# A change to a kernel

A Trainium2 kernel in raw Bass. Each change is traced through the code before it is run; then its result is given, and at the end why.

## The inputs

From the reference program:

~~~python
kernel_name = 'mk_vit_tower_cls_d1_tok_img1024_r4_31c033'
~~~

The reference program's inputs, by name, type and shape:

~~~text
x: float32 [64, 3, 96, 96]
cls_tok: float32 [1, 1, 256]
L0_tok_W: float32 [256, 768]
L0_tok_b: float32 [256]
L0_tok_pos_embd: float32 [1, 36, 256]
L0_attn_Wq: float32 [256, 256]
L0_attn_Wk: float32 [256, 256]
L0_attn_Wv: float32 [256, 256]
L0_attn_Wo: float32 [256, 256]
L0_ffn_gate_w: float32 [16, 256]
L0_ffn_gate_bias: float32 [16]
L0_ffn_w1: float32 [16, 128, 256]
L0_ffn_w2: float32 [16, 256, 128]
L0_ffn_w3: float32 [16, 128, 256]
L0_ffn_ws1: float32 [128, 256]
L0_ffn_ws2: float32 [256, 128]
L0_ffn_ws3: float32 [128, 256]
~~~

## The kernel

This version passes the check below.

~~~python
from contextlib import ExitStack
import numpy as np
import concourse.bass as bass
from concourse import mybir
ALU = mybir.AluOpType
ACT = mybir.ActivationFunctionType
AX = mybir.AxisListType
F32 = mybir.dt.float32
F32R = mybir.dt.float32r
BF16 = mybir.dt.bfloat16
P = 128
B, N, D = 64, 37, 256
HEADS, HD = 16, 16
PC = 6
E, TOPK = 16, 4
GROUPS, TOPG = 4, 2
ITERS = 8
IMGS = B // ITERS
TOK = IMGS * N
TILES = -(-TOK // P)
ROWS = [min(P, TOK - P * t) for t in range(TILES)]
PAIRS = IMGS // 2
HG = 8
NE = E + 1
EPS = 1e-5
NEG = -1e30
SPAN = 64 + N
FILL = {"next": 1, "norm1": 1, "v": 1, "att0a": 1, "att0b": 1, "att1a": 1, "att1b": 1, "att2a": 1, "att2b": 1,
        "att3a": 1, "att3b": 1, "att4a": 1, "att4b": 1, "wo": 1, "norm2": 1, "turn2": 1,
        "route0": 1, "route1": 1, "route2": 1}
assert sum(FILL.values()) == NE + 2
SPLIT = {"turn1": (0, 1, 2), "v": (3,), "att0a": (4,), "att0b": (5,), "att1a": (6,), "att1b": (7, 8), "att2a": (9,),
         "att2b": (10, 11), "att3a": (12,), "att3b": (13, 14), "att4a": (15,), "att4b": (16,)}
assert sum(SPLIT.values(), ()) == tuple(range(NE))
def build(nc, xT, wpT, pos, bias, wqkvo, gateT, gbias, wexp, ident, causal, hmask, vmask, below, out, comb_dram):
    with ExitStack() as ctx:
        def sb(name, shape, dt=F32):
            return ctx.enter_context(nc.sbuf_tensor(name, shape, dt))
        wp_s = sb("wp_s", [P, PC, D])
        tab = sb("tab", [P, TILES, D])
        w_s = sb("w_s", [P, 4, 2, D])
        gate_s = sb("gate_s", [P, 2, E])
        gb_s = sb("gb_s", [P, TILES, E])
        wexp_h = sb("wexp_h", [P, NE, 6, P], F32R)
        wexp_l = sb("wexp_l", [P, NE, 6, P], F32R)
        id_s = sb("id_s", [P, P])
        idb_s = sb("idb_s", [P, SPAN], BF16)
        causal_s = sb("causal_s", [P, HG, N], BF16)
        hmask_s = sb("hmask_s", [P, HG])
        vmask_s = sb("vmask_s", [2 * N, 2])
        below_s = sb("below_s", [P, E, E])
        half_s = sb("half_s", [P, 1])
        eps_s = sb("eps_s", [P, 1])
        shared_s = sb("shared_s", [P, 1])
        x_s = sb("x_s", [P, PC, TOK])
        h_nat = sb("h_nat", [P, TILES, D])
        xn = sb("xn", [P, TILES, D])
        h2 = sb("h2", [P, TILES, D])
        hnT = h2[:].rearrange("p t d -> p (t d)")[:, 0:2 * TOK].rearrange("p (c t) -> p c t", c=2)
        turn = sb("turn", [P, 4 * TOK])
        tT = turn[:, 0:2 * TOK].rearrange("p (c t) -> p c t", c=2)
        v_sb = turn[0:2 * N, 0:PAIRS * D].rearrange("p (m d) -> p m d", d=D)
        st = sb("st", [P, 2, TILES, 6])
        mv = sb("mv", [P, 2, TILES, 2])
        ve = sb("ve", [P, 2, TILES])
        rstd = sb("rstd", [P, 2, TILES])
        qT = sb("qT", [P, 2, IMGS, N])
        kT = sb("kT", [P, 2, IMGS, N])
        oT = qT[:].rearrange("p g m t -> p g (m t)")
        work = sb("work", [P, 4 * HG * N + 2 * HEADS * N])
        bdk = work[:, 0:4 * HG * N].rearrange("p (g m n) -> p g m n", g=2, m=2)
        ex = work[:, 4 * HG * N:].rearrange("p (b h k) -> p b h k", b=2, h=HEADS)
        ecmp = work[:, 0:2 * TILES * E * E].rearrange("p (s t e f) -> p s t e f", s=2, t=TILES, e=E)
        causal_f = work[:, 0:HG * N].rearrange("p (h k) -> p h k", h=HG)
        tmp = sb("tmp", [P, 12 * P])
        th, s1, us, gs = (tmp[:, TOK * n:TOK * n + TOK] for n in range(4))
        bdv = sb("bdv", [2 * N, IMGS, D])
        nmax = sb("nmax", [P, 2, HEADS])
        rsum = sb("rsum", [P, 2, HEADS])
        rinv = sb("rinv", [P, 2, HEADS])
        ptT = sb("ptT", [2 * N, 8, 2, N])
        lg = sb("lg", [P, TILES, E])
        lg1 = sb("lg1", [P, TILES, E])
        sc = sb("sc", [P, TILES, E])
        biased = sb("biased", [P, TILES, E])
        gmax = sb("gmax", [P, TILES, GROUPS])
        gcmp = sb("gcmp", [P, 2, TILES, GROUPS, GROUPS])
        grank = sb("grank", [P, TILES, GROUPS])
        keep = sb("keep", [P, TILES, GROUPS])
        kneg = sb("kneg", [P, TILES, GROUPS])
        sm = sb("sm", [P, TILES, E])
        rank = sb("rank", [P, TILES, E])
        comb = sb("comb", [P, TILES, E])
        combT = sb("combT", [E, TOK])
        x_h = sb("x_h", [P, 2, 2, TOK], F32R)
        x_l = sb("x_l", [P, 2, 2, TOK], F32R)
        h2T = sb("h2T", [P, 2, 2, TOK])
        cb = sb("cb", [P, 2, 2, TOK])
        raw = [a.rearrange("p (c q) -> p c q", c=6) for a in
               (tmp[:, 0:6 * P], tmp[:, 6 * P:12 * P], cb[:].rearrange("p b e t -> p (b e t)")[:, 0:6 * P],
                h2T[:].rearrange("p b c t -> p (b c t)")[:, 0:6 * P])]
        SLOTS = len(raw)
        g_h = sb("g_h", [P, 2, TOK], F32R)
        g_l = sb("g_l", [P, 2, TOK], F32R)
        yo = sb("yo", [P, 2, TOK])
        front = [ctx.enter_context(nc.psum_tensor(f"front{b}", [P, 512], F32)) for b in range(4)]
        ps_h1, ps_h3, ps_y0, ps_y1 = (ctx.enter_context(nc.psum_tensor(n, [P, 512], F32))
                                      for n in ("ps_h1", "ps_h3", "ps_y0", "ps_y1"))
        names = """x_in w_in raw_in0 raw_in1 raw_in2 raw_in3 raw_h raw_l0 raw_l1 tab_sum init
        banks_zero wp_in table_in v_ok v_in patched h_ok h_stat h_agg h_var h_rstd xn_ok xT_ps hnT_ok qk_ps qk_ok v_ps bdv_ok
        bdk0 bdk1 s_ps s_max s_sub s_exp s_sum s_inv s_norm pt_ps pt_ok o_ps o_ok
        wo_ps h2_ok h2_stat h2_agg h2_var h2_rstd x2_ok t2_ps t2_ok xh_ok xl_ok lg_ps lg_exp
        route_step comb_ok ct_ps ct_ok cb_stored cb_in0 cb_in1
        h1_ps h3_ps th_ok s1_ok u_ok y_out g_ok gh_ok gl_ok y_ps yo_ok stored""".split()
        S = {n: ctx.enter_context(nc.semaphore(n)) for n in names}
        block = ctx.enter_context(nc.Block())
        TABLE_LOADS = 3
        CONST_LOADS = 7
        INITS = 6
        ROUTE_STEPS = 18
        PATCH_BANKS = (2, 3, 0)
        def tile(t):
            return slice(P * t, P * t + ROWS[t])
        def parity(buf, i):
            return buf[:, bass.ds(i % 2, 1)].rearrange("p b c t -> p (b c) t")
        def passes(slot):
            before = 0
            for name, n in FILL.items():
                if name == slot:
                    return range(before - 1, before - 1 + n)
                before += n
            return range(0)
        @block.sync
        def _(sp):
            sp.dma_start(wp_s[:], wpT).then_inc(S["wp_in"], 16)
            for dst, src in ((tab[:], pos), (h2[:], bias), (id_s[:], ident)):
                sp.dma_start(dst, src).then_inc(S["table_in"], 16)
            for dst, src in ((w_s[:], wqkvo), (causal_f, causal), (hmask_s[:], hmask), (vmask_s[:], vmask), (gate_s[:], gateT),
                             (gb_s[:], gbias), (below_s[:], below)):
                sp.dma_start(dst, src).then_inc(S["w_in"], 16)
            def load_experts(es):
                for e in es:
                    if e >= SLOTS:
                        sp.wait_ge(S[f"raw_l{e % 2}"], (e - SLOTS) // 2 + 1)
                    sp.dma_start(raw[e % SLOTS], wexp[:, e]).then_inc(S[f"raw_in{e % SLOTS}"], 16)
            def values(i):
                sp.wait_ge(S["v_ok"], (i + 1) * PAIRS)
                for r in range(2):
                    for im in range(2):
                        sp.dma_start(bdv[N * r:N * r + N].rearrange("t (p m) d -> t p m d", m=2)[:, :, im],
                                     v_sb[N * im:N * im + N]).then_inc(S["v_in"], 16)
            def next_images(i):
                sp.wait_ge(S["patched"], (i + 1) * TILES)
                sp.dma_start(x_s[:], xT[bass.ds(i + 1, 1)].rearrange("i p c t -> p (i c) t")) \
                    .then_inc(S["x_in"], 16)
            def weights_rows(i, first):
                sp.wait_ge(S["ct_ok"], i + 1)
                sp.dma_start(comb_dram[bass.ds(i, 1)].rearrange("i e t -> (i e) t"), combT[:]) \
                    .then_inc(S["cb_stored"], 16)
                if not first:
                    sp.wait_ge(S["yo_ok"], i)
                    sp.dma_start(out[:, :, bass.ds((i - 1) * TOK, TOK)], yo[:]).then_inc(S["stored"], 16)
                sp.wait_ge(S["cb_stored"], (i + 1) * 16)
            def spread(i, q, first):
                if q >= 2:
                    sp.wait_ge(S["g_ok"], i * NE + 2 * q - 1)
                elif not first:
                    sp.wait_ge(S["g_ok"], (i - 1) * NE + NE - 2 + 2 * q)
                src = comb_dram[bass.ds(i, 1), 2 * q:2 * q + 2].rearrange("i e t -> i (e t)")
                sp.dma_start(cb[:, q % 2].rearrange("p e t -> p (e t)"), src.to_broadcast([P, 2 * TOK])) \
                    .then_inc(S[f"cb_in{q % 2}"], 16)
            def iteration(i, first, more):
                weights_rows(i, first)
                for q in range(2):
                    spread(i, q, first)
                values(i + 1)
                if more:
                    next_images(i + 1)
                for q in range(2, E // 2):
                    spread(i, q, first)
            sp.sem_inc(S["stored"], 16)
            load_experts(range(SLOTS + 2))
            values(0)
            load_experts(range(SLOTS + 2, NE))
            next_images(0)
            for odd in range(2):
                sp.wait_ge(S[f"raw_l{odd}"], (NE + 1 - odd) // 2)
            iteration(0, True, True)
            with sp.Fori(1, ITERS - 2) as i:
                iteration(i, False, True)
            iteration(ITERS - 2, False, False)
            weights_rows(ITERS - 1, False)
            for q in range(E // 2):
                spread(ITERS - 1, q, False)
            for slot in range(2):
                sp.wait_ge(S[f"cb_in{slot}"], 16 * ITERS * E // 4)
            sp.wait_ge(S["yo_ok"], ITERS)
            sp.dma_start(out[:, :, (ITERS - 1) * TOK:ITERS * TOK], yo[:]).then_inc(S["stored"], 16)
            sp.wait_ge(S["stored"], 16 * (ITERS + 1))
        @block.gpsimd
        def _(pool):
            pool.memset(half_s[:], -0.5).then_inc(S["init"], 1)
            pool.memset(eps_s[:], EPS).then_inc(S["init"], 1)
            pool.memset(shared_s[:], 0.5).then_inc(S["init"], 1)
            pool.wait_ge(S["init"], INITS)
            pool.wait_ge(S["w_in"], 16 * CONST_LOADS)
            def weigh(j, k):
                pool.wait_ge(S["u_ok"], j * NE + k + 1)
                if k >= 1:
                    q = (k - 1) // 2
                    pool.wait_ge(S[f"cb_in{q % 2}"], 16 * (j * (E // 4) + q // 2 + 1))
                if k >= 1:
                    pool.wait_ge(S["gl_ok"], j * NE + k)
                weights = cb[:, (k - 1) // 2 % 2, (k - 1) % 2] if k else shared_s[:].to_broadcast([P, TOK])
                pool.tensor_tensor(gs, us, weights, ALU.mult).then_inc(S["g_ok"], 1)
            def experts(j, slot):
                if j is None:
                    for e in SPLIT.get(slot, ()):
                        if e % 2 == 0:
                            pool.wait_ge(S["raw_h"], e + 1)
                            pool.tensor_tensor(wexp_l[:, e], raw[e % SLOTS], wexp_h[:, e].bitcast(F32),
                                               ALU.subtract).then_inc(S["raw_l0"], 1)
                else:
                    for k in passes(slot):
                        if k + 1 < NE:
                            weigh(j, k + 1)
                    if slot == "route2":
                        pool.wait_ge(S["y_out"], j + 1)
                        pool.tensor_tensor(yo[:], yo[:], parity(h2T, j), ALU.add).then_inc(S["yo_ok"], 1)
            def rstds(i, which, tiles, agg, var, done):
                for t in tiles:
                    r = ROWS[t]
                    pool.wait_ge(S[agg], i * TILES + t + 1)
                    pool.tensor_tensor(ve[0:r, which, t:t + 1], mv[0:r, which, t, 1:2], eps_s[0:r],
                                       ALU.add).then_inc(S[var], 1)
                    pool.wait_ge(S[var], i * TILES + t + 1)
                    pool.tensor_tensor(rstd[0:r, which, t:t + 1], ve[0:r, which, t:t + 1], half_s[0:r],
                                       ALU.pow).then_inc(S[done], 1)
            def iteration(i, j, more):
                for slot in ("norm1", "turn1"):
                    experts(j, slot)
                def heads_apart(p):
                    if p == 0:
                        pool.wait_ge(S["qk_ok"], i * 4 + 4)
                    else:
                        pool.wait_ge(S["s_ps"], i * PAIRS + p)
                    pool.tensor_tensor(
                        bdk[:, 1].rearrange("p m (h k) -> p m h k", h=HG),
                        kT[:, 1, 2 * p:2 * p + 2, None, :].to_broadcast([P, 2, HG, N]),
                        hmask_s[:, None, :, None].to_broadcast([P, 2, HG, N]),
                        ALU.mult).then_inc(S["bdk1"], 1)
                heads_apart(0)
                experts(j, "v")
                for p in range(PAIRS + 1):
                    if p + 1 < PAIRS:
                        heads_apart(p + 1)
                    experts(j, f"att{p}a")
                    if p < PAIRS:
                        pool.wait_ge(S["s_inv"], i * PAIRS + p + 1)
                        pool.tensor_tensor(ex[0:SPAN, p % 2], ex[0:SPAN, p % 2],
                                           rinv[0:SPAN, p % 2, :, None].to_broadcast([SPAN, HEADS, N]),
                                           ALU.mult).then_inc(S["s_norm"], 1)
                    experts(j, f"att{p}b")
                experts(j, "wo")
                rstds(i, 1, range(TILES), "h2_agg", "h2_var", "h2_rstd")
                for slot in ("norm2", "turn2", "route0", "route1"):
                    experts(j, slot)
                if more:
                    rstds(i + 1, 0, range(2), "h_agg", "h_var", "h_rstd")
                experts(j, "route2")
                experts(i, "next")
                if more:
                    rstds(i + 1, 0, range(2, TILES), "h_agg", "h_var", "h_rstd")
            rstds(0, 0, range(TILES), "h_agg", "h_var", "h_rstd")
            iteration(0, None, True)
            with pool.Fori(1, ITERS - 1) as i:
                iteration(i, i - 1, True)
            iteration(ITERS - 1, ITERS - 2, False)
            for slot in list(FILL)[1:]:
                experts(ITERS - 1, slot)
        @block.scalar
        def _(act):
            act.dma_start(x_s[:], xT[0]).then_inc(S["x_in"], 16)
            def experts(j, slot):
                if j is None:
                    for e in SPLIT.get(slot, ()):
                        act.wait_ge(S[f"raw_in{e % SLOTS}"], 16 * (e // SLOTS + 1))
                        act.activation(wexp_h[:, e], raw[e % SLOTS], ACT.Copy).then_inc(S["raw_h"], 1)
                else:
                    for k in passes(slot):
                        if k + 1 < NE:
                            act.wait_ge(S["h1_ps"], j * NE + k + 2)
                            if k >= 0:
                                act.wait_ge(S["s1_ok"], j * NE + k + 1)
                            act.activation(th, ps_h1[:, 0:TOK], ACT.Tanh, scale=0.5).then_inc(S["th_ok"], 1)
                        if 0 <= k < NE:
                            act.wait_ge(S["g_ok"], j * NE + k + 1)
                            if k >= 2:
                                act.wait_ge(S["y_ps"], j * NE + k - 1)
                            act.activation(g_h[:, k % 2], gs, ACT.Copy).then_inc(S["gh_ok"], 1)
                    if slot == "route2":
                        act.wait_ge(S["y_ps"], (j + 1) * NE)
                        act.wait_ge(S["stored"], 16 * (j + 1))
                        act.activation(yo[:, 0], ps_y0[:, 0:TOK], ACT.Copy)
                        act.activation(yo[:, 1], ps_y1[:, 0:TOK], ACT.Copy).then_inc(S["y_out"], 1)
            def iteration(i, j):
                experts(j, "norm1")
                for t in range(TILES):
                    act.wait_ge(S["xT_ps"], i * TILES + t + 1)
                    act.activation(hnT[:, :, tile(t)],
                                   front[2 + t % 2][:, 0:2 * P].rearrange("p (c t) -> p c t", c=2)[:, :, 0:ROWS[t]],
                                   ACT.Copy).then_inc(S["hnT_ok"], 1)
                experts(j, "turn1")
                for n in range(4):
                    g, is_k = divmod(n, 2)
                    act.wait_ge(S["qk_ps"], i * 4 + n + 1)
                    act.activation((kT if is_k else qT)[:, g], front[n][:, 0:TOK].rearrange("p (m t) -> p m t", t=N),
                                   ACT.Copy, scale=1.0 if is_k else HD ** -0.5).then_inc(S["qk_ok"], 1)
                for p in range(PAIRS):
                    act.wait_ge(S["v_ps"], i * PAIRS + p + 1)
                    act.activation(v_sb[:, p], front[p][0:2 * N, 0:D], ACT.Copy).then_inc(S["v_ok"], 1)
                experts(j, "v")
                for p in range(PAIRS + 1):
                    experts(j, f"att{p}a")
                    if p < PAIRS:
                        act.wait_ge(S["s_sub"], i * PAIRS + p + 1)
                        act.activation(ex[0:SPAN, p % 2], ex[0:SPAN, p % 2], ACT.Exp).then_inc(S["s_exp"], 1)
                    if p >= 1:
                        q = p - 1
                        for hf in range(2):
                            act.wait_ge(S["pt_ps"], (i * PAIRS + q) * 2 + hf + 1)
                            act.activation(
                                ptT[:, 4 * hf:4 * hf + 4],
                                front[2 + hf][0:2 * N, :].rearrange("p (c m t) -> p c m t", c=4, m=2)[:, :, :, 0:N],
                                ACT.Copy).then_inc(S["pt_ok"], 1)
                    if p < PAIRS:
                        act.wait_ge(S["v_in"], (i + 1) * 64)
                        for odd in range(2):
                            vals = bdv[:, 2 * p:2 * p + 2].rearrange("t m (g o d) -> t (m g) o d", o=2, d=HD)[:, :, odd]
                            act.activation(vals, vals, ACT.Copy, scale=vmask_s[:, odd:odd + 1]).then_inc(S["bdv_ok"], 1)
                    experts(j, f"att{p}b")
                experts(j, "wo")
                experts(j, "norm2")
                if j is None:
                    act.wait_ge(S["raw_l1"], NE // 2)
                for t in range(TILES):
                    act.wait_ge(S["t2_ps"], i * TILES + t + 1)
                    turned = front[2 + t % 2][:].rearrange("p (c t) -> p c t", c=4)[:, :, 0:ROWS[t]]
                    act.activation(tT[:, :, tile(t)], turned[:, 2:4], ACT.Copy).then_inc(S["t2_ok"], 1)
                    act.activation(parity(h2T, i)[:, :, tile(t)], turned[:, 0:2], ACT.Copy).then_inc(S["t2_ok"], 1)
                act.wait_ge(S["w_in"], 16 * CONST_LOADS)
                act.wait_ge(S["t2_ok"], (i + 1) * TILES * 2)
                act.activation(parity(x_h, i), tT, ACT.Copy).then_inc(S["xh_ok"], 1)
                experts(j, "turn2")
                act.wait_ge(S["lg_ps"], i + 1)
                act.activation(lg[:], front[0][:, 0:TILES * E].rearrange("p (t e) -> p t e", e=E), ACT.Exp,
                               scale=-1.0).then_inc(S["lg_exp"], 1)
                for slot in ("route0", "route1", "route2"):
                    experts(j, slot)
                experts(i, "next")
                act.wait_ge(S["ct_ps"], i + 1)
                act.activation(combT[:], front[1][0:E, 0:TOK], ACT.Copy).then_inc(S["ct_ok"], 1)
            iteration(0, None)
            with act.Fori(1, ITERS) as i:
                iteration(i, i - 1)
            for slot in list(FILL)[1:]:
                experts(ITERS - 1, slot)
        @block.vector
        def _(dve):
            for b in front:
                dve.memset(b[:], 0.0).then_inc(S["banks_zero"], 1)
            dve.memset(xn[:], 0.0).then_inc(S["init"], 1)
            dve.wait_ge(S["table_in"], 16 * TABLE_LOADS)
            dve.tensor_tensor(tab[:], tab[:], h2[:], ALU.add).then_inc(S["tab_sum"], 1)
            dve.wait_ge(S["w_in"], 16 * CONST_LOADS)
            dve.tensor_copy(idb_s[:], id_s[:, 0:SPAN]).then_inc(S["init"], 1)
            dve.tensor_copy(causal_s[:], causal_f).then_inc(S["init"], 1)
            dve.wait_ge(S["tab_sum"], 1)
            def experts(j, slot):
                if j is None:
                    for e in SPLIT.get(slot, ()):
                        if e % 2 == 1:
                            dve.wait_ge(S["raw_h"], e + 1)
                            dve.tensor_tensor(wexp_l[:, e], raw[e % SLOTS], wexp_h[:, e].bitcast(F32),
                                              ALU.subtract).then_inc(S["raw_l1"], 1)
                    return
                for k in passes(slot):
                    if k + 1 < NE:
                        dve.wait_ge(S["th_ok"], j * NE + k + 2)
                        if k >= 0:
                            dve.wait_ge(S["u_ok"], j * NE + k + 1)
                        dve.scalar_tensor_tensor(s1, th, 1.0, ps_h1[:, 0:TOK], ALU.add,
                                                 ALU.mult).then_inc(S["s1_ok"], 1)
                    if 0 <= k < NE:
                        dve.wait_ge(S["gh_ok"], j * NE + k + 1)
                        if k >= 2:
                            dve.wait_ge(S["y_ps"], j * NE + k - 1)
                        dve.tensor_tensor(g_l[:, k % 2], gs, g_h[:, k % 2].bitcast(F32),
                                          ALU.subtract).then_inc(S["gl_ok"], 1)
                    if k + 1 < NE:
                        dve.wait_ge(S["s1_ok"], j * NE + k + 2)
                        dve.wait_ge(S["h3_ps"], j * NE + k + 2)
                        if k >= 0:
                            dve.wait_ge(S["g_ok"], j * NE + k + 1)
                        dve.tensor_tensor(us, s1, ps_h3[:, 0:TOK],
                                          ALU.mult).then_inc(S["u_ok"], 1)
            def norm_stats(i, t, which, bank, ps, other, res, pre):
                r = ROWS[t]
                dve.wait_ge(S[ps], i * TILES + t + 1)
                dve.tensor_tensor(res[0:r, t], front[bank][0:r, 0:D], other[0:r, t],
                                  ALU.add).then_inc(S[pre + "_ok"], 1)
                dve.wait_ge(S[pre + "_ok"], i * TILES + t + 1)
                dve.bn_stats(st[0:r, which, t], res[0:r, t]).then_inc(S[pre + "_stat"], 1)
                dve.wait_ge(S["w_in"], 16 * CONST_LOADS)
                dve.wait_ge(S[pre + "_stat"], i * TILES + t + 1)
                dve.bn_aggr(mv[0:r, which, t], st[0:r, which, t]).then_inc(S[pre + "_agg"], 1)
            def norm_apply(i, which, res, pre, done):
                for t in range(TILES):
                    r = ROWS[t]
                    dve.wait_ge(S[pre + "_agg"], i * TILES + t + 1)
                    dve.wait_ge(S[pre + "_rstd"], i * TILES + t + 1)
                    dve.tensor_scalar(xn[0:r, t], res[0:r, t], mv[0:r, which, t, 0:1],
                                      rstd[0:r, which, t:t + 1], ALU.subtract, ALU.mult).then_inc(S[done], 1)
            def embed_stats(i, t):
                norm_stats(i, t, 0, PATCH_BANKS[t], "patched", tab, h_nat, "h")
            def embed_apply(i):
                norm_apply(i, 0, h_nat, "h", "xn_ok")
            def iteration(i, j, more):
                experts(j, "norm1")
                experts(j, "turn1")
                def heads_apart(p):
                    if p == 0:
                        dve.wait_ge(S["qk_ok"], i * 4 + 4)
                    if p >= 1:
                        dve.wait_ge(S["s_ps"], i * PAIRS + p)
                    dve.tensor_tensor(
                        bdk[:, 0].rearrange("p m (h k) -> p m h k", h=HG),
                        kT[:, 0, 2 * p:2 * p + 2, None, :].to_broadcast([P, 2, HG, N]),
                        hmask_s[:, None, :, None].to_broadcast([P, 2, HG, N]),
                        ALU.mult).then_inc(S["bdk0"], 1)
                heads_apart(0)
                experts(j, "v")
                for p in range(PAIRS + 1):
                    if p < PAIRS:
                        dve.wait_ge(S["s_ps"], i * PAIRS + p + 1)
                        for g in range(2):
                            a = dve.tensor_reduce(nmax[0:SPAN, p % 2, HG * g:HG * g + HG],
                                                  front[g][0:SPAN, 0:HG * N].rearrange("p (h k) -> p h k", h=HG),
                                                  AX.X, ALU.max, negate=True)
                        a.then_inc(S["s_max"], 1)
                        dve.wait_ge(S["s_max"], i * PAIRS + p + 1)
                        if p >= 2:
                            dve.wait_ge(S["pt_ps"], (i * PAIRS + p - 1) * 2)
                        for g in range(2):
                            a = dve.tensor_tensor(
                                ex[0:SPAN, p % 2, HG * g:HG * g + HG],
                                front[g][0:SPAN, 0:HG * N].rearrange("p (h k) -> p h k", h=HG),
                                nmax[0:SPAN, p % 2, HG * g:HG * g + HG, None].to_broadcast([SPAN, HG, N]), ALU.add)
                        a.then_inc(S["s_sub"], 1)
                    experts(j, f"att{p}a")
                    if p + 1 < PAIRS:
                        heads_apart(p + 1)
                    if p < PAIRS:
                        dve.wait_ge(S["s_exp"], i * PAIRS + p + 1)
                        dve.tensor_reduce(rsum[0:SPAN, p % 2], ex[0:SPAN, p % 2], AX.X,
                                          ALU.add).then_inc(S["s_sum"], 1)
                        dve.wait_ge(S["s_sum"], i * PAIRS + p + 1)
                        dve.reciprocal(rinv[0:SPAN, p % 2], rsum[0:SPAN, p % 2]).then_inc(S["s_inv"], 1)
                    experts(j, f"att{p}b")
                    if p >= 1:
                        q = p - 1
                        dve.wait_ge(S["o_ps"], i * PAIRS + q + 1)
                        dve.tensor_copy(oT[:, :, 2 * N * q:2 * N * (q + 1)],
                                        front[2][:, 0:4 * N].rearrange("p (g t) -> p g t", g=2)) \
                            .then_inc(S["o_ok"], 1)
                experts(j, "wo")
                for t in range(TILES):
                    norm_stats(i, t, 1, t % 2, "wo_ps", h_nat, h2, "h2")
                norm_apply(i, 1, h2, "h2", "x2_ok")
                experts(j, "norm2")
                dve.wait_ge(S["w_in"], 16 * CONST_LOADS)
                dve.wait_ge(S["xh_ok"], i + 1)
                dve.tensor_tensor(parity(x_l, i), tT, parity(x_h, i).bitcast(F32),
                                  ALU.subtract).then_inc(S["xl_ok"], 1)
                experts(j, "turn2")
                r = i * ROUTE_STEPS
                dve.wait_ge(S["lg_exp"], i + 1)
                dve.tensor_scalar(lg1[:], lg[:], 1.0, None, ALU.add).then_inc(S["route_step"], 1)
                dve.wait_ge(S["route_step"], r + 1)
                dve.reciprocal(sc[:], lg1[:]).then_inc(S["route_step"], 1)
                dve.wait_ge(S["route_step"], r + 2)
                dve.tensor_tensor(biased[:], sc[:], gb_s[:], ALU.add).then_inc(S["route_step"], 1)
                dve.wait_ge(S["route_step"], r + 3)
                by_group = biased[:].rearrange("p t (g k) -> p (t g) k", g=GROUPS)
                dve.tensor_reduce(gmax[:].rearrange("p t g -> p (t g)"), by_group, AX.X, ALU.max).then_inc(S["route_step"], 1)
                dve.wait_ge(S["route_step"], r + 4)
                mine = gmax[:, :, :, None].to_broadcast([P, TILES, GROUPS, GROUPS])
                other = gmax[:, :, None, :].to_broadcast([P, TILES, GROUPS, GROUPS])
                lower = below_s[:, None, 0:GROUPS, 0:GROUPS].to_broadcast([P, TILES, GROUPS, GROUPS])
                dve.tensor_tensor(gcmp[:, 0], other, mine, ALU.is_gt)
                dve.tensor_tensor(gcmp[:, 1], other, mine, ALU.is_equal).then_inc(S["route_step"], 1)
                dve.wait_ge(S["route_step"], r + 5)
                dve.tensor_tensor(gcmp[:, 1], gcmp[:, 1], lower, ALU.mult).then_inc(S["route_step"], 1)
                dve.wait_ge(S["route_step"], r + 6)
                dve.tensor_tensor(gcmp[:, 0], gcmp[:, 0], gcmp[:, 1], ALU.add).then_inc(S["route_step"], 1)
                dve.wait_ge(S["route_step"], r + 7)
                dve.tensor_reduce(grank[:], gcmp[:, 0], AX.X, ALU.add).then_inc(S["route_step"], 1)
                dve.wait_ge(S["route_step"], r + 8)
                if j is not None and more:
                    embed_stats(i + 1, 0)
                experts(j, "route0")
                dve.tensor_scalar(keep[:], grank[:], float(TOPG), None, ALU.is_lt).then_inc(S["route_step"], 1)
                dve.wait_ge(S["route_step"], r + 9)
                dve.tensor_scalar(kneg[:], keep[:], -1.0, -NEG, ALU.add, ALU.mult).then_inc(S["route_step"], 1)
                dve.wait_ge(S["route_step"], r + 10)
                masked = sm[:].rearrange("p t (g k) -> p (t g) k", g=GROUPS)
                shape = [P, TILES * GROUPS, E // GROUPS]
                dve.tensor_tensor(masked, by_group,
                                  keep[:].rearrange("p t g -> p (t g)")[:, :, None].to_broadcast(shape), ALU.mult).then_inc(S["route_step"], 1)
                dve.wait_ge(S["route_step"], r + 11)
                dve.tensor_tensor(masked, masked,
                                  kneg[:].rearrange("p t g -> p (t g)")[:, :, None].to_broadcast(shape), ALU.add).then_inc(S["route_step"], 1)
                dve.wait_ge(S["route_step"], r + 12)
                experts(j, "route1")
                mine = sm[:, :, :, None].to_broadcast([P, TILES, E, E])
                other = sm[:, :, None, :].to_broadcast([P, TILES, E, E])
                lower = below_s[:, None, 0:E, 0:E].to_broadcast([P, TILES, E, E])
                dve.tensor_tensor(ecmp[:, 0], other, mine, ALU.is_gt)
                dve.tensor_tensor(ecmp[:, 1], other, mine, ALU.is_equal).then_inc(S["route_step"], 1)
                dve.wait_ge(S["route_step"], r + 13)
                dve.tensor_tensor(ecmp[:, 1], ecmp[:, 1], lower, ALU.mult).then_inc(S["route_step"], 1)
                dve.wait_ge(S["route_step"], r + 14)
                if j is None:
                    embed_stats(i + 1, 0)
                if more:
                    embed_stats(i + 1, 1)
                dve.tensor_tensor(ecmp[:, 0], ecmp[:, 0], ecmp[:, 1], ALU.add).then_inc(S["route_step"], 1)
                dve.wait_ge(S["route_step"], r + 15)
                dve.tensor_reduce(rank[:], ecmp[:, 0], AX.X, ALU.add).then_inc(S["route_step"], 1)
                dve.wait_ge(S["route_step"], r + 16)
                dve.tensor_scalar(rank[:], rank[:], float(TOPK), 0.5, ALU.is_lt, ALU.mult).then_inc(S["route_step"], 1)
                dve.wait_ge(S["route_step"], r + 17)
                dve.tensor_tensor(comb[:], rank[:], sc[:], ALU.mult).then_inc(S["route_step"], 1)
                experts(j, "route2")
                experts(i, "next")
                if more:
                    embed_stats(i + 1, 2)
                    embed_apply(i + 1)
            for t in range(TILES):
                embed_stats(0, t)
            embed_apply(0)
            iteration(0, None, True)
            with dve.Fori(1, ITERS - 1) as i:
                iteration(i, i - 1, True)
            iteration(ITERS - 1, ITERS - 2, False)
            for slot in list(FILL)[1:]:
                experts(ITERS - 1, slot)
        @block.tensor
        def _(pe):
            def patch(t):
                for c in range(PC):
                    m = pe.matmul(front[PATCH_BANKS[t]][0:ROWS[t], 0:D], x_s[:, c, tile(t)], wp_s[:, c],
                                  start=(c == 0), stop=(c == PC - 1))
                m.then_inc(S["patched"], 1)
            pe.wait_ge(S["banks_zero"], len(front))
            pe.wait_ge(S["x_in"], 16)
            pe.wait_ge(S["wp_in"], 16)
            for t in range(TILES):
                patch(t)
            pe.wait_ge(S["w_in"], 16 * CONST_LOADS)
            pe.wait_ge(S["init"], INITS)
            def split_product(o, stat_h, stat_l, mov_h, mov_l, first, last):
                pe.matmul(o, stat_h, mov_h, start=first, stop=False)
                pe.matmul(o, stat_h, mov_l, start=False, stop=False)
                return pe.matmul(o, stat_l, mov_h, start=False, stop=last)
            def up(j, k):
                for w, o in ((0, ps_h1), (1, ps_h3)):
                    if k >= 1 and w == 0:
                        pe.wait_ge(S["s1_ok"], j * NE + k)
                    if k >= 1 and w == 1:
                        pe.wait_ge(S["u_ok"], j * NE + k)
                    for d in range(2):
                        c = 2 * w + d
                        m = split_product(o[:, 0:TOK], wexp_h[:, k, c], wexp_l[:, k, c],
                                          parity(x_h, j)[:, d], parity(x_l, j)[:, d], d == 0, d == 1)
                    m.then_inc(S["h3_ps" if w else "h1_ps"], 1)
            def down(j, k):
                pe.wait_ge(S["gl_ok"], j * NE + k + 1)
                for d, o in ((0, ps_y0), (1, ps_y1)):
                    m = split_product(o[:, 0:TOK], wexp_h[:, k, 4 + d], wexp_l[:, k, 4 + d],
                                      g_h[:, k % 2], g_l[:, k % 2], k == 0, k == NE - 1)
                m.then_inc(S["y_ps"], 1)
            def experts(j, slot):
                if j is None:
                    return
                for k in passes(slot):
                    if k == -1:
                        pe.wait_ge(S["xl_ok"], j + 1)
                    if k + 1 < NE:
                        up(j, k + 1)
                    if 1 <= k <= NE:
                        down(j, k - 1)
            def iteration(i, j, more):
                experts(j, "norm1")
                for t in range(TILES):
                    pe.wait_ge(S["xn_ok"], i * TILES + t + 1)
                    if t >= 2:
                        pe.wait_ge(S["hnT_ok"], i * TILES + t - 1)
                    for c in range(2):
                        m = pe.transpose(front[2 + t % 2][:, P * c:P * c + P], xn[:, t, P * c:P * c + P], id_s[:])
                    m.then_inc(S["xT_ps"], 1)
                experts(j, "turn1")
                pe.wait_ge(S["hnT_ok"], (i + 1) * TILES)
                for n in range(4):
                    g, is_k = divmod(n, 2)
                    if n == 1 and j is not None:
                        pe.wait_ge(S["ct_ok"], i)
                    for c in range(2):
                        m = pe.matmul(front[n][:, 0:TOK], w_s[:, is_k, c, P * g:P * g + P], hnT[:, c],
                                      start=(c == 0), stop=(c == 1))
                    m.then_inc(S["qk_ps"], 1)
                for p in range(PAIRS):
                    pe.wait_ge(S["qk_ok"], i * 4 + p + 1)
                    for c in range(2):
                        m = pe.matmul(front[p][0:2 * N, 0:D], hnT[:, c, 2 * N * p:2 * N * (p + 1)], w_s[:, 2, c],
                                      start=(c == 0), stop=(c == 1))
                    m.then_inc(S["v_ps"], 1)
                experts(j, "v")
                for p in range(PAIRS + 1):
                    if p < PAIRS:
                        pe.wait_ge(S["bdk0"], i * PAIRS + p + 1)
                        pe.wait_ge(S["bdk1"], i * PAIRS + p + 1)
                        if p == 0:
                            pe.wait_ge(S["v_ok"], (i + 1) * PAIRS)
                        else:
                            pe.wait_ge(S["s_sub"], i * PAIRS + p)
                        for g in range(2):
                            pe.matmul(front[g][0:SPAN, 0:HG * N], idb_s[:], causal_s[:].rearrange("k h q -> k (h q)"),
                                      start=True, stop=False)
                            for im in range(2):
                                m = pe.matmul(front[g][64 * im:64 * im + N, 0:HG * N], qT[:, g, 2 * p + im],
                                              bdk[:, g, im], start=False, stop=True)
                        m.then_inc(S["s_ps"], 1)
                    experts(j, f"att{p}a")
                    if p >= 1:
                        q = p - 1
                        pe.wait_ge(S["s_norm"], i * PAIRS + q + 1)
                        if q >= 1:
                            pe.wait_ge(S["o_ok"], i * PAIRS + q)
                        for hf in range(2):
                            for c in range(4):
                                h = 8 * hf + 2 * c
                                m = pe.transpose(front[2 + hf][0:2 * N, P * c:P * c + SPAN],
                                                 ex[0:SPAN, q % 2, h:h + 2].rearrange("p h k -> p (h k)"),
                                                 id_s[0:SPAN, 0:SPAN])
                            m.then_inc(S["pt_ps"], 1)
                    experts(j, f"att{p}b")
                    if p >= 1:
                        pe.wait_ge(S["bdv_ok"], (i * PAIRS + q + 1) * 2)
                        for hf in range(2):
                            pe.wait_ge(S["pt_ok"], (i * PAIRS + q) * 2 + hf + 1)
                            for im in range(2):
                                for c in range(4):
                                    col = 2 * N * hf + N * im
                                    m = pe.matmul(front[2][32 * c:32 * c + 32, col:col + N],
                                                  bdv[:, 2 * q + im, P * hf + 32 * c:P * hf + 32 * c + 32],
                                                  ptT[:, 4 * hf + c, im], start=True, stop=True)
                        m.then_inc(S["o_ps"], 1)
                experts(j, "wo")
                pe.wait_ge(S["o_ok"], (i + 1) * PAIRS)
                for t in range(TILES):
                    if t >= 2:
                        pe.wait_ge(S["h2_ok"], i * TILES + t - 1)
                    for c in range(2):
                        m = pe.matmul(front[t % 2][0:ROWS[t], 0:D], oT[:, c, tile(t)], w_s[:, 3, c],
                                      start=(c == 0), stop=(c == 1))
                    m.then_inc(S["wo_ps"], 1)
                experts(j, "norm2")
                for t in range(TILES):
                    pe.wait_ge(S["x2_ok"], i * TILES + t + 1)
                    if t >= 2:
                        pe.wait_ge(S["t2_ok"], (i * TILES + t - 1) * 2)
                    for c in range(4):
                        src = h2 if c < 2 else xn
                        m = pe.transpose(front[2 + t % 2][:, P * c:P * c + P], src[:, t, P * (c % 2):P * (c % 2) + P],
                                         id_s[:])
                    m.then_inc(S["t2_ps"], 1)
                experts(j, "turn2")
                pe.wait_ge(S["t2_ok"], (i + 1) * TILES * 2)
                for t in range(TILES):
                    for c in range(2):
                        m = pe.matmul(front[0][0:ROWS[t], E * t:E * t + E], tT[:, c, tile(t)], gate_s[:, c],
                                      start=(c == 0), stop=(c == 1))
                m.then_inc(S["lg_ps"], 1)
                if more:
                    pe.wait_ge(S["x_in"], (i + 2) * 16)
                    patch(0)
                experts(j, "route0")
                if more:
                    patch(1)
                experts(j, "route1")
                if more:
                    pe.wait_ge(S["lg_exp"], i + 1)
                    patch(2)
                experts(j, "route2")
                experts(i, "next")
                pe.wait_ge(S["route_step"], (i + 1) * ROUTE_STEPS)
                for t in range(TILES):
                    m = pe.transpose(front[1][0:E, tile(t)], comb[0:ROWS[t], t], id_s[0:ROWS[t], 0:ROWS[t]])
                m.then_inc(S["ct_ps"], 1)
            iteration(0, None, True)
            with pe.Fori(1, ITERS - 1) as i:
                iteration(i, i - 1, True)
            iteration(ITERS - 1, ITERS - 2, False)
            for slot in list(FILL)[1:]:
                experts(ITERS - 1, slot)
def _lay_out(inp):
    def rows(a):
        return np.ascontiguousarray(a.reshape(-1, P, a.shape[-1]).transpose(1, 0, 2))
    def tiled(a):
        full = np.zeros((TILES * P, a.shape[-1]), a.dtype)
        full[:TOK] = a
        return np.ascontiguousarray(full.reshape(TILES, P, -1).transpose(1, 0, 2))
    x = inp["x"]
    G = x.shape[-1] // 16
    patches = x.reshape(B, 3, G, 16, G, 16).transpose(1, 3, 5, 0, 2, 4).reshape(PC * P, B, G * G)
    xT = np.zeros((PC * P, B, N), x.dtype)
    xT[:, :, 1:] = patches
    xT = xT.reshape(PC, P, ITERS, TOK).transpose(2, 1, 0, 3)
    pos = np.concatenate([inp["cls_tok"][0], inp["L0_tok_pos_embd"][0]])
    bias = np.zeros((N, D), x.dtype)
    bias[1:] = inp["L0_tok_b"]
    wqkvo = np.stack([rows(inp["L0_attn_" + n]) for n in ("Wq", "Wk", "Wv", "Wo")], axis=1)
    w1 = np.concatenate([inp["L0_ffn_ws1"][None], inp["L0_ffn_w1"]])
    w3 = np.concatenate([inp["L0_ffn_ws3"][None], inp["L0_ffn_w3"]])
    w2 = np.concatenate([inp["L0_ffn_ws2"][None], inp["L0_ffn_w2"]])
    up = np.stack([w1, w3], axis=1).reshape(NE, 2, P, 2, P).transpose(4, 0, 1, 3, 2).reshape(P, NE, 4, P)
    down = w2.transpose(2, 0, 1).reshape(P, NE, 2, P)
    ch = np.arange(D)
    causal = np.zeros((P, N))
    causal[:N] = causal[64:SPAN] = np.where(np.arange(N)[None, :] > np.arange(N)[:, None], NEG, 0.0)
    return {
        "xT": xT, "wpT": rows(inp["L0_tok_W"].T), "pos": tiled(np.tile(pos, (IMGS, 1))),
        "bias": tiled(np.tile(bias, (IMGS, 1))), "wqkvo": wqkvo, "gateT": rows(inp["L0_ffn_gate_w"].T),
        "gbias": np.broadcast_to(inp["L0_ffn_gate_bias"], (P, TILES, E)), "wexp": np.concatenate([up, down], axis=2),
        "ident": np.eye(P, dtype=np.float32),
        "causal": np.repeat(causal[:, None], HG, axis=1).astype(np.float32),
        "hmask": (np.arange(P)[:, None] // HD == np.arange(HG)).astype(np.float32),
        "vmask": (np.arange(2 * N)[:, None] // N == np.arange(2)).astype(np.float32),
        "below": np.broadcast_to(np.tri(E, k=-1, dtype=np.float32), (P, E, E)),
    }
def kernel(**inputs):
    import concourse.bacc as _bacc
    from concourse.bass_utils import run_bass_kernel_spmd as _run
    nc = _bacc.Bacc("TRN2", target_bir_lowering=False, num_devices=1)
    laid = _lay_out({k: np.asarray(v) for k, v in inputs.items()})
    arrays, args = {}, []
    for name, a in laid.items():
        a = np.ascontiguousarray(a)
        arrays[f"in_{name}_dram"] = a
        args.append(nc.dram_tensor(f"in_{name}_dram", a.shape, mybir.dt.from_np(a.dtype), kind="ExternalInput").ap())
    args.append(nc.dram_tensor("out_dram", (P, 2, B * N), F32, kind="ExternalOutput").ap())
    args.append(nc.dram_tensor("token_weights", (ITERS, E, TOK), F32, kind="Internal").ap())
    build(nc, *args)
    r = _run(nc, [arrays], core_ids=[0])
    got = r.results[0]["out_dram"]
    return np.ascontiguousarray(got.transpose(2, 1, 0)).reshape(B, N, D)
~~~

## The check

Each version is built for the chip and then run in the instruction-level simulator with its race detector on. The run must end, and the outputs must be finite and agree with the reference within bounds. A version can fail by a data race, a semaphore race, a deadlock, NaN or inf, wrong values, a read of memory that it has not written, or a refusal by the build. The simulator fills memory that was never written with NaN and refuses most reads of bytes that still belong to an earlier tile. The race detector takes semaphore waits and drains, with what follows from them, as order. Queue order serves between TensorE's matmuls and transposes, except in the row-tile case below; on another engine it does not order a compute instruction's write after an earlier compute instruction's read, whatever the distance. It also counts as data races, when nothing orders them, two engines on one PSUM bank and 32-partition quadrant, reads included; two matmuls from different row tiles of one tiling mode into one bank and quadrant; and two Pool instructions in which different Q7 cores both read or both write the same 16 partitions, the cores being counted from each operand's start partition. A wait on an engine's compute instruction covers its earlier compute instructions. Most reads of SBUF or PSUM bytes last written under another tensor's name are refused, padding included.

## Change 1, to the kernel above

~~~diff
--- before.py
+++ after.py
@@ -29,8 +29,7 @@
         "att3a": 1, "att3b": 1, "att4a": 1, "att4b": 1, "wo": 1, "norm2": 1, "turn2": 1,
         "route0": 1, "route1": 1, "route2": 1}
 assert sum(FILL.values()) == NE + 2
-SPLIT = {"turn1": (0, 1, 2), "v": (3,), "att0a": (4,), "att0b": (5,), "att1a": (6,), "att1b": (7, 8), "att2a": (9,),
-         "att2b": (10, 11), "att3a": (12,), "att3b": (13, 14), "att4a": (15,), "att4b": (16,)}
+SPLIT = {'turn1': (0, 1, 2), 'v': (3,), 'att0b': (4,), 'att1b': (5, 6), 'att2b': (7,), 'att3b': (8, 9), 'att4b': (10, 11), 'norm2': (12,), 'turn2': (13,), 'route0': (14, 15), 'route1': (16,)}
 assert sum(SPLIT.values(), ()) == tuple(range(NE))
 def build(nc, xT, wpT, pos, bias, wqkvo, gateT, gbias, wexp, ident, causal, hmask, vmask, below, out, comb_dram):
     with ExitStack() as ctx:
@@ -97,8 +96,7 @@
         h2T = sb("h2T", [P, 2, 2, TOK])
         cb = sb("cb", [P, 2, 2, TOK])
         raw = [a.rearrange("p (c q) -> p c q", c=6) for a in
-               (tmp[:, 0:6 * P], tmp[:, 6 * P:12 * P], cb[:].rearrange("p b e t -> p (b e t)")[:, 0:6 * P],
-                h2T[:].rearrange("p b c t -> p (b c t)")[:, 0:6 * P])]
+               (tmp[:, 0:6 * P], tmp[:, 6 * P:12 * P], cb[:].rearrange("p b e t -> p (b e t)")[:, 0:6 * P])]
         SLOTS = len(raw)
         g_h = sb("g_h", [P, 2, TOK], F32R)
         g_l = sb("g_l", [P, 2, TOK], F32R)
@@ -106,7 +104,7 @@
         front = [ctx.enter_context(nc.psum_tensor(f"front{b}", [P, 512], F32)) for b in range(4)]
         ps_h1, ps_h3, ps_y0, ps_y1 = (ctx.enter_context(nc.psum_tensor(n, [P, 512], F32))
                                       for n in ("ps_h1", "ps_h3", "ps_y0", "ps_y1"))
-        names = """x_in w_in raw_in0 raw_in1 raw_in2 raw_in3 raw_h raw_l0 raw_l1 tab_sum init
+        names = """x_in w_in raw_in0 raw_in1 raw_in2 raw_h raw_l tab_sum init
         banks_zero wp_in table_in v_ok v_in patched h_ok h_stat h_agg h_var h_rstd xn_ok xT_ps hnT_ok qk_ps qk_ok v_ps bdv_ok
         bdk0 bdk1 s_ps s_max s_sub s_exp s_sum s_inv s_norm pt_ps pt_ok o_ps o_ok
         wo_ps h2_ok h2_stat h2_agg h2_var h2_rstd x2_ok t2_ps t2_ok xh_ok xl_ok lg_ps lg_exp
@@ -141,7 +139,7 @@
             def load_experts(es):
                 for e in es:
                     if e >= SLOTS:
-                        sp.wait_ge(S[f"raw_l{e % 2}"], (e - SLOTS) // 2 + 1)
+                        sp.wait_ge(S["raw_l"], e - SLOTS + 1)
                     sp.dma_start(raw[e % SLOTS], wexp[:, e]).then_inc(S[f"raw_in{e % SLOTS}"], 16)
             def values(i):
                 sp.wait_ge(S["v_ok"], (i + 1) * PAIRS)
@@ -181,10 +179,10 @@
             sp.sem_inc(S["stored"], 16)
             load_experts(range(SLOTS + 2))
             values(0)
-            load_experts(range(SLOTS + 2, NE))
+            load_experts(range(SLOTS + 2, 2 * SLOTS))
             next_images(0)
-            for odd in range(2):
-                sp.wait_ge(S[f"raw_l{odd}"], (NE + 1 - odd) // 2)
+            load_experts(range(2 * SLOTS, NE))
+            sp.wait_ge(S["raw_l"], NE)
             iteration(0, True, True)
             with sp.Fori(1, ITERS - 2) as i:
                 iteration(i, False, True)
@@ -216,10 +214,9 @@
             def experts(j, slot):
                 if j is None:
                     for e in SPLIT.get(slot, ()):
-                        if e % 2 == 0:
-                            pool.wait_ge(S["raw_h"], e + 1)
-                            pool.tensor_tensor(wexp_l[:, e], raw[e % SLOTS], wexp_h[:, e].bitcast(F32),
-                                               ALU.subtract).then_inc(S["raw_l0"], 1)
+                        pool.wait_ge(S["raw_h"], e + 1)
+                        pool.tensor_tensor(wexp_l[:, e], raw[e % SLOTS], wexp_h[:, e].bitcast(F32),
+                                           ALU.subtract).then_inc(S["raw_l"], 1)
                 else:
                     for k in passes(slot):
                         if k + 1 < NE:
@@ -341,8 +338,6 @@
                     experts(j, f"att{p}b")
                 experts(j, "wo")
                 experts(j, "norm2")
-                if j is None:
-                    act.wait_ge(S["raw_l1"], NE // 2)
                 for t in range(TILES):
                     act.wait_ge(S["t2_ps"], i * TILES + t + 1)
                     turned = front[2 + t % 2][:].rearrange("p (c t) -> p c t", c=4)[:, :, 0:ROWS[t]]
@@ -378,11 +373,6 @@
             dve.wait_ge(S["tab_sum"], 1)
             def experts(j, slot):
                 if j is None:
-                    for e in SPLIT.get(slot, ()):
-                        if e % 2 == 1:
-                            dve.wait_ge(S["raw_h"], e + 1)
-                            dve.tensor_tensor(wexp_l[:, e], raw[e % SLOTS], wexp_h[:, e].bitcast(F32),
-                                              ALU.subtract).then_inc(S["raw_l1"], 1)
                     return
                 for k in passes(slot):
                     if k + 1 < NE:
~~~

### Trace

1. The hunks in order.
- `SPLIT`: experts 12 to 16 move to `norm2`, `turn2`, `route0` (14, 15) and `route1` (16); the att slots are thinned.
- `raw`: three slots, with the `h2T` view dropped.
- `names`: `raw_in3`, `raw_l0` and `raw_l1` go, `raw_l` comes.
- `load_experts`: waits `raw_l >= e - 2`.
- sync prologue: loads 0..4, `values(0)`, load 5, `next_images(0)`, loads 6..16, then `raw_l >= 17`.
- gpsimd: subtracts for every expert.
- scalar: loses the `raw_l1` wait before the `t2_ps` loop.
- vector: loses its subtracts.

2. SPLIT coverage. The slots concatenate to 0..16 in order, so the assert holds. Every new slot name is called on both scalar and gpsimd: `norm2`, `turn2`, `route0` and `route1` appear in scalar's iteration, and also in gpsimd's loop that follows `rstds`. No remaining line names a removed semaphore. SBUF use does not grow.

3. Operand legality. Pool now also takes the odd experts: `raw`, `wexp_h` bitcast to F32, and output `wexp_l`, all in SBUF over 128 partitions. That is the form it already used for even experts. `raw_l` has one incrementer, Pool in expert order, so `raw_l >= n` means experts 0..n-1 are done and no other increments can meet the wait.

4. Does the load chain stall? Loads 3 and 4 wait for `raw_l` 1 and 2, which Pool gives in `turn1`. `values(0)` needs `v_ok >= 4`. ACT reaches that after experts 0..2, whose loads need no wait. Load 5 waits 3. In a middle trip, ACT's `att3b` needs expert 9, whose load waits `raw_l >= 7`, meaning expert 6, which Pool did in `att1b`. `att4b` needs expert 11, which waits 9, meaning expert 8 in Pool's `att3b`. ACT's `norm2` needs 12, which waits 10 (expert 9). `turn2` needs 13, which waits 11 (expert 10). `route0` needs 14 and 15, which wait 12 and 13; expert 12 is Pool's `norm2`, after rstds whose inputs do not depend on ACT's `norm2`. `route1` needs 16, which waits 14 (expert 13). No cycle forms. `x_in` reaches 32 through `next_images(0)`, issued after load 5. PE's wait before `patch(0)` is therefore met.

5. Slot refills. Load e overwrites slot e % 3, last read by ACT and by Pool for expert e-3. Pool's subtract waits `raw_h`, so `raw_l >= e-2` covers both readers. `raw_in` counts are `16 * (e // 3 + 1)`; slot 1 for expert 16 gives 96, matching loads 1, 4, 7, 10, 13, 16. No two loads of one slot are in flight together.

6. Who reads `wexp_l` first? PE runs `up(0, 0)` in `experts(0, "next")`, reading expert 0. PE has waited `x2_ok`, which follows `h2_rstd`; Pool emits that after expert 11. Expert 12 is first needed in iteration 1 during the attention slots. By then PE has waited `xn_ok` for i = 1. DVE gives that after `h_rstd`, which Pool increments after `route1`. The weights are in order.

7. `cb` and `h2T`. Slot 2 is in `cb`. `spread(0, 0, True)` comes after `sp.wait_ge(S["raw_l"], NE)`, so it is safe. `h2T` is no longer a raw slot, so losing the wait before ACT writes it costs nothing there. Did the removed wait guard anything more?

8. `tmp` carries both `raw` slots 0 and 1 and the working tiles. TOK is 8 * 37 = 296. `th` is columns 0:296, `s1` 296:592, `us` 592:888, `gs` 888:1184. Slot 0 is columns 0:768, slot 1 is 768:1536. Expert 15 sits in slot 0 and expert 16 in slot 1. Pool reads them in `route0` and `route1`.

9. The first write to `th` is ACT's in `experts(0, "next")`, pass k = -1: `act.wait_ge(S["h1_ps"], 1)`, then `act.activation(th, ps_h1[:, 0:TOK], ACT.Tanh, ...)`. The `s1_ok` wait is skipped at k = -1. Is Pool's read of `raw[15 % 3]` ordered before it?
- ACT's own waits: `raw_in1 >= 96` for expert 16 implies only `raw_l >= 14`, so experts 0..13.
- `h1_ps` comes from PE, which has waited `xl_ok >= 1`, `t2_ok`, `x_in >= 32` and `lg_exp >= 1`. `x_in` implies `raw_l >= 3`. `xl_ok` and `t2_ok` carry Pool's progress only through `h2_rstd`, so expert 11. ACT issues `lg_exp` before its own `route0`.
- `patch(1)` and `patch(2)` add no Pool wait. PE's `route_step` wait comes after `next`, and DVE's route steps never wait on Pool.

Nothing orders Pool's subtract of expert 15, over columns 0:768, before ACT's write of 0:296. Expert 14 is in slot 2 and does not matter here.

10. The same gap continues. DVE's `s1` (296:592, slot 0) waits `th_ok`, and its `us` (592:888, both slots) waits `s1_ok` and `h3_ps`. Neither waits for experts 15 or 16 on Pool. Pool's own `gs` write waits `u_ok`, too late to help. In the old code the odd experts were covered by the removed `raw_l1` wait, and the even ones by Pool's order ahead of `h2_rstd`. Both covers are gone for 15 and 16.

11. Weighing. The load chain runs without a cycle, and operands, counters and weight reads close. What remains is the write of `th` against Pool's read of slot 0 for expert 15. It is unordered by any semaphore chain, so the detector should report it whatever the timing. If the write also came first in time, `wexp_l[:, 15]` would be wrong, but the race comes before any comparison of values. The forecast is a data race on `tmp` at the end of iteration 0.

Verdict before the run: it fails with a data race (chance of passing: 4 in 100).

### Result

The version failed with a data race.

~~~text
RaceCondition: Single-core race (core 0)
WRITE(tmp) without proper synchronization with prior op READ(tmp) which is Pool instruction #44, but this WRITE is only synchronized with Pool instructions through #42.
Prior Instruction I-364 :  PL TensorTensor wait:S[raw_h]>=16 out=[dt.float32r@wexp_l_set+11520:[[13056, 128], [1, 768]]] in=[dt.float32@tmp_set:[[1536, 128], [1, 768]], dt.float32@wexp_h_set+11520:[[13056, 128], [1, 768]]] op=AluOpType.subtract  update:S[raw_l]++1
Current Instruction I-864 : ACT Activation wait:S[h1_ps]>=1 out=[dt.float32@tmp_set:[[1536, 128], [1, 296]]] in=[dt.float32@ps_h1_set:[[512, 128], [1, 296]], 0, 0.5, 0] func=ActivationFunctionType.Tanh  update:S[th_ok]++1
~~~

## Trying a fix

Step 9 found this: I-364, waiting for raw_h >= 16, is Pool's subtract of expert 15, instruction #44; I-864 is ACT's first th write, synchronized with Pool only through #42. ACT must wait for raw_l >= NE, covering expert 16 too.

~~~diff
--- before.py
+++ after.py
@@ -353,4 +353,6 @@
                 for slot in ("route0", "route1", "route2"):
                     experts(j, slot)
+                if j is None:
+                    act.wait_ge(S["raw_l"], NE)
                 experts(i, "next")
                 act.wait_ge(S["ct_ps"], i + 1)
~~~

The wait puts the first th write after all 17 subtracts, and th_ok, s1_ok and u_ok carry that order to s1, us and gs. Pool's last subtract needs only raw_h >= 17, which ACT gives in route1 before waiting, so no cycle arises. raw_l ends at 17, and the wait runs once. A hidden second fault is the remaining risk, and the retraced counts and buffer reuse show none. Chance of passing: 93 in 100.

The patched version passed the check.

The run confirms the order the check needs; the patched version was not run on a chip. It cures the fault and keeps the change. "ACT must wait" for `NE` is too strong: `th` meets slot 0 alone, so 16 would do there; 17 serves DVE's `us`, which meets slot 1. `th` thus loses its overlap with expert 16's subtract. "needs only" omits Pool's earlier waits. PE could wait before `experts(i, "next")` instead (not run).

## Why change 1 failed

The rule comes from the check and from the Trainium skill's architecture overview, which calls unsynchronised access to one memory a real hazard between engines. Before the change, Pool's subtracts preceded its `h2_rstd` and DVE's its own `x2_ok`; ACT's `t2_ps` wait followed both. A chip could overwrite `raw` before Pool reads it and corrupt `wexp_l` (not run).

The trace in hindsight. The forecast was right, and step 9 decided it: ACT ordered only through expert 13 fits the message's gap of two Pool instructions. The result settles the pair of step 9. Step 10's further overlaps, `s1` and `us` on DVE, were not reported, since the run stopped at the first pair; the patched version has them ordered behind the new wait through `th_ok`. Step 11's "What remains" is too narrow: ACT's own Copy also reads slot 0 for expert 15, and by the check's rule queue order does not put ACT's `th` write after that read. The new wait covers it too, since Pool's subtract waits `raw_h`. That the load chain of step 4 runs without a cycle is supported by the patched version, which keeps it with one more wait.

To carry over. When work that reads a shared scratch buffer is moved to later slots, recompute which of its instructions the next writer's existing waits still cover; here a refill wait lagging by three experts left the last three uncovered.
